# A change to a kernel

A Trainium2 kernel in raw Bass. Each change is traced through the code before it is run; then its result is given, and at the end why.

## The inputs

From the reference program:

~~~python
kernel_name = 'mk_adaln_d1_jaxref_r8_2682d9'
_drawn_inputs = setup_inputs
def setup_inputs(seed: int=0):
    np.random.seed(seed)
    _w = jnp.asarray
    def _L0_attn_setup():
        import jax, jax.numpy as jnp
        import numpy as np
        DIM_IN, DIM_K, DIM_V, NH = (128, 128, 128, 16)
        DK, DV = (DIM_K // NH, DIM_V // NH)
        key = jax.random.key(seed)
        kx, kq, kk, kv = jax.random.split(key, 4)
        x = jax.random.normal(kx, (4, 256, DIM_IN), dtype=jnp.float32)
        Wq = jax.random.normal(kq, (DIM_K, DIM_IN), dtype=jnp.float32) / np.sqrt(DIM_IN)
        Wk = jax.random.normal(kk, (DK, DIM_IN), dtype=jnp.float32) / np.sqrt(DIM_IN)
        Wv = jax.random.normal(kv, (DV, DIM_IN), dtype=jnp.float32) / np.sqrt(DIM_IN)
        return {'x': x, 'Wq': Wq, 'Wk': Wk, 'Wv': Wv}
    _L0_attn_in = _L0_attn_setup()
    def _L0_ffn_setup():
        import jax, jax.numpy as jnp
        import numpy as np
        TOP_K = 2
        key = jax.random.key(seed)
        ks = jax.random.split(key, 6)
        B, T, H, E, F = (2, 256, 128, 8, 512)
        s = 0.02
        return {'hidden_states': jax.random.normal(ks[0], (B, T, H), dtype=jnp.float32), 'router_w': jax.random.normal(ks[1], (E, H), dtype=jnp.float32) * s, 'w1': jax.random.normal(ks[2], (E, F, H), dtype=jnp.float32) * s, 'b1': jax.random.normal(ks[3], (E, F), dtype=jnp.float32) * s, 'w2': jax.random.normal(ks[4], (E, H, F), dtype=jnp.float32) * s, 'b2': jax.random.normal(ks[5], (E, H), dtype=jnp.float32) * s}
    _L0_ffn_in = _L0_ffn_setup()
    _L0_c = _w((lambda *s: np.random.randn(*s).astype(np.float32) * 0.05)(8, 128))
    _L0_wmod = _w((lambda *s: np.random.randn(*s).astype(np.float32) * 0.05)(128, 6 * 128) * 128 ** (-0.5))
    _d = {'L0_attn_x': _L0_attn_in['x'], 'L0_attn_Wq': _L0_attn_in['Wq'], 'L0_attn_Wk': _L0_attn_in['Wk'], 'L0_attn_Wv': _L0_attn_in['Wv'], 'L0_ffn_router_w': _L0_ffn_in['router_w'], 'L0_ffn_w1': _L0_ffn_in['w1'], 'L0_ffn_b1': _L0_ffn_in['b1'], 'L0_ffn_w2': _L0_ffn_in['w2'], 'L0_ffn_b2': _L0_ffn_in['b2'], 'L0_c': _L0_c, 'L0_wmod': _L0_wmod}
    _x0 = _d['L0_attn_x']
    _d['L0_attn_x'] = jax.random.normal(jax.random.fold_in(jax.random.key(seed), 1), (8, 512, 128), dtype=_x0.dtype)
    del _x0
    return _d
def setup_inputs(seed=0):
    import zlib
    import numpy as np
    out = dict(_drawn_inputs(seed))
    spreads = {}
    factors = {'L0_ffn_router_w': 6.366,
     'L0_ffn_w1': 6.052,
     'L0_ffn_b1': 8.0,
     'L0_ffn_w2': 5.951,
     'L0_ffn_b2': 8.0}
    for name, (base, spread) in spreads.items():
        noise = np.random.default_rng([zlib.crc32(name.encode()), seed]).standard_normal(out[name].shape)
        drawn = base * np.exp(spread * noise) if base else spread * noise
        out[name] = jnp.asarray(drawn.astype(out[name].dtype))
    for name, factor in factors.items():
        out[name] = (out[name] * factor).astype(out[name].dtype)
    return out
~~~

## The kernel

This version passes the check below. Parts that the changes do not touch are left out, as marked.

~~~python
import concourse.bass as bass
from concourse import mybir
from contextlib import ExitStack
FP32 = mybir.dt.float32
BF16 = mybir.dt.bfloat16
I32 = mybir.dt.int32
ALU = mybir.AluOpType
ACT = mybir.ActivationFunctionType
AX = mybir.AxisListType
B, S, D = 8, 512, 128
NH, DK = 16, 8
T = S // 128
NT = B * T
E, F = 8, 512
# ... lines 15 to 25 stand in the diff
    def link(self, ins):
        ins.then_inc(self.sem, 1)
        self.at = self.at + 1
        self.eng.wait_ge(self.sem, self.at)
        if self.passed:
            self.eng.sem_inc(self.passed, 1)
def split_in_three(own, whole, rest, part):
    own.link(own.eng.tensor_copy(part[:, 0, :], whole))
    own.link(own.eng.tensor_tensor(rest, whole, part[:, 0, :], ALU.subtract))
    own.link(own.eng.tensor_copy(part[:, 1, :], rest))
    own.link(own.eng.tensor_tensor(part[:, 2, :], rest, part[:, 1, :], ALU.subtract))
def adaln_block(nc, x, wq_t, wk_t, wv_t, router_t, w1_t, b1_t, w2_t, b2, c_t, wmod, constants, shift_rows, out):
# ... lines 38 to 45 stand in the diff
        def sb(name, shape, dt=FP32):
            return ctx.enter_context(nc.sbuf_tensor(name, shape, dt))
# ... lines 48 to 56 stand in the diff
        rw = sb("rw", [D, E])
        wm = sb("wm", [D, 6 * D])
# ... lines 59 to 65 stand in the diff
        silu_wide = sb("silu_wide", [D, B, 128])
        mod_col = sb("mod_col", [D, 2, B])
        mod_row = sb("mod_row", [128, B, 4, D])
        GA, SB, CB, GB = range(4)
        eps = sb("eps", [128, 1])
        zero = sb("zero", [128, 1])
        ps = ctx.enter_context(nc.psum_tensor("ps", [128, 8 * 512], FP32))
        def bank(n, count=1):
            return ps[:, 512 * n:512 * (n + count)]
        loaded = sem("loaded")
        x_loaded = sem("x_loaded")
        experts_loaded = sem("experts_loaded")
        passed = sem("passed")
        dve_own = sem("dve_own")
        act_own = sem("act_own")
        pool_own = sem("pool_own")
        silu_exp = sem("silu_exp")
        silu_done = sem("silu_done")
        col_done = sem("col_done")
        row_done = sem("row_done")
        const_set = sem("const_set")
# ... lines 87 to 92 stand in the diff
                eng.dma_start(cT[:], c_t).then_inc(loaded, 16)
                eng.dma_start(wm[:], wmod).then_inc(loaded, 16)
# ... lines 95 to 98 left out
                eng.dma_start(consts[:], constants).then_inc(loaded, 16)
                eng.dma_start(W1[:, :, 0:F], w1_t).then_inc(experts_loaded, 16)
# ... lines 101 to 123 stand in the diff
                own.link(eng.tensor_tensor(siluT[:], silu_den[:], cT[:], ALU.mult))
                eng.tensor_copy(silu_wide[:], siluT[:, :, None].to_broadcast([D, B, 128])).then_inc(silu_done, 1)
                eng.wait_ge(col_done, 1)
                eng.tensor_copy(mod_col[:, 1, :], bank(0)[:, 0:B]).then_inc(dve_own, 1)
                own.at += 1
                own.link(eng.tensor_scalar(mod_col[:, 0, :], bank(0)[:, B:2 * B], 1.0, None, ALU.add))
                for n, b in enumerate(ROW_ORDER):
                    eng.wait_ge(row_done, n + 1)
                    eng.tensor_copy(mod_row[:, b, :, :], bank(b)).then_inc(dve_own, 1)
# ... lines 133 to 145 left out
            def _(eng):
                eng.wait_ge(silu_done, 1)
                eng.wait_ge(loaded, SETUP)
                eng.matmul(bank(0)[:, 0:B], wm[:, 0:D], siluT[:], start=True, stop=True)
                eng.matmul(bank(0)[:, B:2 * B], wm[:, D:2 * D], siluT[:], start=True, stop=True).then_inc(col_done, 1)
                for b in ROW_ORDER:
                    if b == 0:
                        eng.wait_ge(dve_own, 5)
                    eng.matmul(bank(b), silu_wide[:, b, :], wm[:, 2 * D:6 * D], start=True, stop=True).then_inc(row_done, 1)
        with ExitStack() as c1:
            def sb1(name, shape, dt=FP32):
                return c1.enter_context(nc.sbuf_tensor(name, shape, dt))
            stats = [sb1(f"stats{p}", [128, T, 6]) for p in (0, 1)]
            mean_var = [sb1(f"mean_var{p}", [128, T, 2]) for p in (0, 1)]
            rstd = [sb1(f"rstd{p}", [128, T]) for p in (0, 1)]
            xn = [sb1(f"xn{p}", [128, T, D]) for p in (0, 1)]
# ... lines 162 to 169 left out
            LN_OPS = 2 * T + 2
            SPLIT_OPS = 8
            with nc.Block() as block:
                @block.vector
                def _(eng):
# ... lines 175 to 179 left out
                    def tile_of(b, t):
                        return X[:, bass.ds(b * T + t, 1), :].rearrange("p a d -> p (a d)")
# ... lines 182 to 213 left out
                def _(eng):
                    def root(i, p):
                        b = i * 2 + p
                        eng.wait_ge(ln_own, b * LN_OPS + 2 * T + 1)
                        nc.scalar.activation(rstd[p][:], rstd[p][:], ACT.Sqrt, bias=eps[:]).then_inc(std_done, 1)
                    def batch(i, p):
                        b = i * 2 + p
                        eng.wait_ge(xT_done, b + 1)
                        eng.wait_ge(proj_done, i * 2)
                        nc.scalar.activation(hT[p][:], bank(4 * p), ACT.Identity, bias=mod_col[:, 1, bass.ds(b, 1)],
                                             scale=mod_col[:, 0, bass.ds(b, 1)]).then_inc(hT_done, 1)
                        eng.wait_ge(proj_done, b + 1)
                        eng.wait_ge(split_own, i * (2 * SPLIT_OPS))
                        nc.scalar.copy(qk[p][:, 0, :], bank(4 * p + 1)).then_inc(qk_copied, 1)
                        nc.scalar.copy(qk[p][0:DK, 1, :], bank(4 * p + 2)[0:DK, :]).then_inc(qk_copied, 1)
# ... lines 229 to 234 left out
                def _(eng):
                    def batch(i, p):
# ... lines 237 to 239 left out
                        for t in range(T):
                            ins = eng.transpose(bank(4 * p)[:, 128 * t:128 * (t + 1)], xn[p][:, t, :], ident)
# ... lines 242 to 247 left out
                        for t in range(T):
                            ins = eng.matmul(bank(4 * p + 3)[:, DK * t:DK * (t + 1)], hT[p][:, 128 * t:128 * (t + 1)], wv[:],
# ... lines 250 to 255 left out
                def _(eng):
                    def batch(i, p):
                        b = i * 2 + p
                        own = Chain(eng, split_own, b * SPLIT_OPS, passed)
                        eng.wait_ge(qk_copied, b * 2 + 2)
                        eng.wait_ge(stored[p], i * 48)
                        eng.sem_inc(passed, 1)
                        for n, rows in ((0, D), (1, DK)):
                            split_in_three(own, qk[p][0:rows, n, :], rest[p][0:rows, n, :], parts[p][0:rows, n, :, :])
                    with eng.Fori(0, B // 2) as i:
                        batch(i, 0)
                        batch(i, 1)
# ... lines 268 to 284 left out
        with ExitStack() as c2:
            def sb2(name, shape, dt=FP32):
                return c2.enter_context(nc.sbuf_tensor(name, shape, dt))
            Q = [sb2(f"Q{p}", [128, NH, S], BF16) for p in (0, 1)]
            KM = [sb2(f"KM{p}", [128, S], BF16) for p in (0, 1)]
            KS = [sb2(f"KS{p}", [128, S], BF16) for p in (0, 1)]
            V = [sb2(f"V{p}", [128, T, QUAD]) for p in (0, 1)]
            P = [sb2(f"P{p}", [128, G, S]) for p in (0, 1)]
# ... lines 293 to 302 left out
            GP = 2 * NG
# ... lines 304 to 312 left out
                def _(eng):
                    for p in (0, 1):
                        eng.memset(Q[p][:], 0.0).then_inc(op_set, 1)
                        eng.memset(KM[p][:], 0.0).then_inc(op_set, 1)
                        eng.memset(KS[p][:], 0.0).then_inc(op_set, 1)
                @block.sync
                def _(eng):
                    eng.wait_ge(op_set, 6)
                    for p in (0, 1):
                        for blk in range(3):
                            eng.dma_start(KS[p][QUAD * blk + 24:QUAD * blk + 32, :], shift_rows).then_inc(op_set, 16)
                    eng.wait_ge(op_set, 6 + 6 * 16)
            with nc.Block() as block:
# ... lines 326 to 363 left out
                def _(eng):
# ... lines 365 to 399 left out
                    def turn(i, last):
                        ring = i * (GP * RING) + 2 * G * T + 1
                        for m in range(GP):
                            for s in range(T):
# ... lines 404 to 406 left out
                                ahead = not (last and m >= GP - 2)
# ... lines 408 to 434 left out
                def _(eng):
# ... lines 436 to 454 left out
                def _(eng):
# ... lines 456 to 502 left out
                def _(eng):
                    def split(n, m, ring):
# ... lines 505 to 507 left out
                        eng.sem_inc(passed, 1)
                        split_in_three(own, neg_max_T[m % 2][:], max_rest[m % 2][:], max_parts[m % 2])
                    def add(i, p):
# ... lines 511 to 513 left out
                        for t in range(T):
                            ga = mod_row[:, bass.ds(b, 1), GA, :].rearrange("p a d -> p (a d)")
                            eng.tensor_tensor(gated[:, t, :], att[p][:, t, :], ga, ALU.mult).then_inc(x1_own, 1)
                        eng.wait_ge(x1_own, b * X1_OPS + T)
                        x1 = X[:, bass.ds(b * T, T), :]
                        eng.tensor_tensor(x1, x1, gated[:], ALU.add).then_inc(x1_own, 1)
                        eng.wait_ge(x1_own, (b + 1) * X1_OPS)
                    def turn(i, last):
                        ring = i * (GP * RING) + 2 * G * T + 1
                        for m in range(GP):
# ... lines 524 to 530 left out
                            if m == NG:
                                add(i, 0)
                        add(i, 1)
                    split(0, 0, 2 * G * T)
# ... lines 535 to 575 stand in the diff
                        eng.tensor_copy(logits[:, bass.ds(b * T, T), :],
                                        bank(4 * p + 1)[:, 0:T * E].rearrange("p (t e) -> p t e", t=T)).then_inc(logit_out, 1)
# ... lines 578 to 581 left out
                        out_of_bank(i, 1)
                @block.gpsimd
# ... lines 584 to 627 stand in the diff
                            ins = eng.matmul(bank(4 * p + 1)[:, E * t:E * (t + 1)], hT[p][:, 128 * t:128 * (t + 1)], rw[:],
# ... lines 629 to 638 stand in the diff
                return c4.enter_context(nc.sbuf_tensor(name, shape, dt))
            best = sb4("best", [128, 2, NT])
            hot = sb4("hot", [128, 2, NT, E])
            masked = sb4("masked", [128, NT, E])
# ... lines 643 to 646 left out
            zeros = sb4("zeros", [128, NT])
# ... lines 648 to 651 left out
            tiles = sb4("tiles", [128, E])
            tiles_to = sb4("tiles_to", [128, E])
# ... lines 654 to 660 stand in the diff
            def over_tiles(a):
                return a[:, None, :].to_broadcast([128, NT, E])
            with nc.Block() as block:
                @block.vector
                def _(eng):
# ... lines 666 to 678 left out
                    eng.tensor_tensor(gap[:], best[:, 1, :], best[:, 0, :], ALU.subtract).then_inc(gap_done, 1)
# ... lines 680 to 694 left out
                    own.link(eng.tensor_tensor(work[:], work[:], total[:], ALU.subtract))
                    own.link(eng.tensor_tensor(work[:], work[:], bank(0)[:, 0:NT * E].rearrange("p (n e) -> p n e", e=E), ALU.add))
# ... lines 697 to 704 stand in the diff
                    own.link(eng.tensor_scalar(expert_f[:], expert_f[:], float(E - 1), None, ALU.min))
                    own.link(eng.tensor_copy(tile_expert[:], expert_f[:]))
                @block.scalar
                def _(eng):
                    eng.wait_ge(gap_done, 1)
                    nc.scalar.activation(share[:], gap[:], ACT.Exp, bias=zero[:]).then_inc(share_done, 1)
                @block.tensor
                def _(eng):
                    eng.wait_ge(top_own, 3 + 5 + 1 + 5 + 1)
# ... lines 714 to 902 stand in the diff
    import numpy as np
    from concourse import bacc
    from concourse.bass_utils import run_bass_kernel_spmd
    def laid(a, *axes):
        a = np.asarray(a)
# ... lines 908 to 919 stand in the diff
        "wk_t": laid(L0_attn_Wk, 1, 0),
        "wv_t": laid(L0_attn_Wv, 1, 0),
# ... lines 922 to 937 left out
~~~

## The check

Each version is built for the chip and then run in the instruction-level simulator with its race detector on. The run must end, and the outputs must be finite and agree with the reference within bounds. A version can fail by a data race, a semaphore race, a deadlock, NaN or inf, wrong values, a read of memory that it has not written, or a refusal by the build. The simulator fills memory that was never written with NaN and refuses most reads of bytes that still belong to an earlier tile.

## Change 1, to the kernel above

~~~diff
--- before.py
+++ after.py
@@ -15,11 +15,13 @@
 FC = F // 128
 TS = 256
 NST = (2 * B * S + E * (TS - 1)) // TS
+ROWS = NST * TS // 128
 G = 4
 NG = NH // G
 SCALE = DK ** -0.5
 EPS = 1e-5
 QUAD = 32
+CONSTS = 4 * 128 + E + 2 * NT + 1
 class Chain:
     def __init__(self, eng, sem, at=0, passed=None):
         self.eng, self.sem, self.at, self.passed = eng, sem, at, passed
@@ -38,8 +40,8 @@
     q_parts = nc.dram_tensor("q_parts", (B, 3, D, S), BF16, kind="Internal").ap()
     k_parts = nc.dram_tensor("k_parts", (B, 3 * DK, S), BF16, kind="Internal").ap()
     v_cols = nc.dram_tensor("v_cols", (B, 128, T * QUAD), FP32, kind="Internal").ap()
-    x_sorted = nc.dram_tensor("x_sorted", (NST * TS, D), FP32, kind="Internal").ap()
-    y_sorted = nc.dram_tensor("y_sorted", (NST * TS, D), FP32, kind="Internal").ap()
+    h_rows = nc.dram_tensor("h_rows", (B * S, D), FP32, kind="Internal").ap()
+    y_rows = nc.dram_tensor("y_rows", (2 * B * S + NST * TS, D), FP32, kind="Internal").ap()
     out_rows = out.rearrange("b s d -> (b s) d")
     ctx = ExitStack()
     with ctx:
@@ -48,9 +50,12 @@
         def sem(name):
             return ctx.enter_context(nc.semaphore(name))
         X = sb("X", [128, NT, D])
-        consts = sb("consts", [128, 3 * 128 + E + NST])
+        consts = sb("consts", [128, CONSTS])
         ident, before, ones = (consts[:, 128 * n:128 * (n + 1)] for n in range(3))
-        to_end, tile_number = consts[:, 3 * 128:3 * 128 + E], consts[:, 3 * 128 + E:]
+        line = consts[:, 384:512]
+        to_end, tile_number = consts[:, 512:512 + E], line[:, 0:NST]
+        number = consts[:, 512 + E:512 + E + 2 * NT].rearrange("p (n c) -> p n c", c=2)
+        past_end = consts[:, CONSTS - 1:]
         wq = sb("wq", [D, D])
         wk = sb("wk", [D, DK])
         wv = sb("wv", [D, DK])
@@ -59,7 +64,6 @@
         W1 = sb("W1", [128, E, F + FC])
         W2 = sb("W2", [128, E, FC, D])
         b2_row = sb("b2_row", [128, E, D])
-        zero_row = sb("zero_row", [128, D])
         cT = sb("cT", [D, B])
         siluT = sb("siluT", [D, B])
         silu_den = sb("silu_den", [D, B])
@@ -87,6 +91,18 @@
         guard_tmp = sb("guard_tmp", [128, 2, D * B])
         SETUP = 7 * 16
         ROW_ORDER = list(range(1, B)) + [0]
+        def one(tensor, n):
+            return tensor[:, bass.ds(n, 1), :].rearrange("p a d -> p (a d)")
+        def layer_stats(eng, stats, mean_var, rstd, own):
+            with eng.Fori(0, B) as b:
+                for t in range(T):
+                    eng.bn_stats(one(stats, b * T + t), one(X, b * T + t)).then_inc(own, 1)
+            eng.wait_ge(own, NT)
+            with eng.Fori(0, B) as b:
+                for t in range(T):
+                    eng.bn_aggr(one(mean_var, b * T + t), one(stats, b * T + t)).then_inc(own, 1)
+            eng.wait_ge(own, 2 * NT)
+            eng.tensor_copy(rstd[:], mean_var[:, :, 1]).then_inc(own, 1)
         with nc.Block() as block:
             @block.sync
             def _(eng):
@@ -101,23 +117,19 @@
                 eng.dma_start(W1[:, :, F:], b1_t).then_inc(experts_loaded, 16)
                 eng.dma_start(W2[:], w2_t).then_inc(experts_loaded, 16)
                 eng.dma_start(b2_row[:].rearrange("p e d -> p (e d)"), b2.rearrange("e d -> (e d)").partition_broadcast(128)).then_inc(experts_loaded, 16)
-                eng.wait_ge(const_set, 3)
-                eng.dma_start(x_sorted.rearrange("(p n) d -> p n d", p=128),
-                              zero_row[:, None, :].to_broadcast([128, NST * TS // 128, D])).then_inc(experts_loaded, 16)
                 eng.wait_ge(loaded, SETUP)
                 eng.wait_ge(x_loaded, 16)
             @block.scalar
             def _(eng):
                 eng.dma_start(X[:], x.rearrange("b (t p) d -> p (b t) d", p=128)).then_inc(x_loaded, 16)
                 eng.wait_ge(loaded, SETUP)
-                eng.wait_ge(const_set, 3)
+                eng.wait_ge(const_set, 2)
                 nc.scalar.activation(silu_den[:], cT[:], ACT.Exp, bias=zero[:], scale=-1.0).then_inc(silu_exp, 1)
             @block.vector
             def _(eng):
                 own = Chain(eng, dve_own)
                 eng.memset(eps[:], EPS).then_inc(const_set, 1)
                 eng.memset(zero[:], 0.0).then_inc(const_set, 1)
-                eng.memset(zero_row[:], 0.0).then_inc(const_set, 1)
                 eng.wait_ge(silu_exp, 1)
                 own.link(eng.tensor_scalar(silu_den[:], silu_den[:], 1.0, None, ALU.add))
                 own.link(eng.reciprocal(silu_den[:], silu_den[:]))
@@ -535,41 +547,35 @@
                     with eng.Fori(0, B // 2 - 1) as i:
                         turn(i, False)
                     turn(B // 2 - 1, True)
-        H2 = sb("H2", [128, NT, D])
         logits = sb("logits", [128, NT, E])
         with ExitStack() as c3:
             def sb3(name, shape, dt=FP32):
                 return c3.enter_context(nc.sbuf_tensor(name, shape, dt))
-            stats = [sb3(f"r_stats{p}", [128, T, 6]) for p in (0, 1)]
-            mean_var = [sb3(f"r_mean_var{p}", [128, T, 2]) for p in (0, 1)]
-            rstd = [sb3(f"r_rstd{p}", [128, T]) for p in (0, 1)]
+            stats = sb3("r_stats", [128, NT, 6])
+            mean_var = sb3("r_mean_var", [128, NT, 2])
+            rstd = sb3("r_rstd", [128, NT])
             xn = [sb3(f"r_xn{p}", [128, T, D]) for p in (0, 1)]
             hn = [sb3(f"r_hn{p}", [128, T, D]) for p in (0, 1)]
             hT = [sb3(f"r_hT{p}", [D, S]) for p in (0, 1)]
-            ln2_own, std2_done, xn2_done, xn_used, h2_kept, h2T_done, h2T_out, logit_done, logit_out = (
-                sem(n) for n in ("ln2_own", "std2_done", "xn2_done", "xn_used", "h2_kept", "h2T_done", "h2T_out", "logit_done", "logit_out"))
+            ln2_own, std2_done, xn2_done, xn_used, h2T_done, h2T_out, logit_done, logit_out = (
+                sem(n) for n in ("ln2_own", "std2_done", "xn2_done", "xn_used", "h2T_done", "h2T_out", "logit_done", "logit_out"))
+            h_stored = [sem(f"h_stored{p}") for p in (0, 1)]
             with nc.Block() as block:
                 @block.vector
                 def _(eng):
-                    def tile_of(b, t):
-                        return X[:, bass.ds(b * T + t, 1), :].rearrange("p a d -> p (a d)")
+                    layer_stats(eng, stats, mean_var, rstd, ln2_own)
+                    eng.wait_ge(std2_done, 1)
+                    eng.reciprocal(rstd[:], rstd[:]).then_inc(ln2_own, 1)
+                    eng.wait_ge(ln2_own, 2 * NT + 2)
                     def normalize(i, p):
                         b = i * 2 + p
-                        eng.wait_ge(xn_used, i * (2 * 2))
-                        for t in range(T):
-                            eng.bn_stats(stats[p][:, t, :], tile_of(b, t)).then_inc(ln2_own, 1)
-                        eng.wait_ge(ln2_own, b * LN_OPS + T)
-                        eng.sem_inc(passed, 1)
-                        for t in range(T):
-                            eng.bn_aggr(mean_var[p][:, t, :], stats[p][:, t, :]).then_inc(ln2_own, 1)
-                        eng.wait_ge(ln2_own, b * LN_OPS + 2 * T)
-                        eng.tensor_copy(rstd[p][:], mean_var[p][:, :, 1]).then_inc(ln2_own, 1)
-                        eng.wait_ge(std2_done, b + 1)
-                        eng.reciprocal(rstd[p][:], rstd[p][:]).then_inc(ln2_own, 1)
-                        eng.wait_ge(ln2_own, (b + 1) * LN_OPS)
-                        for t in range(T):
-                            eng.tensor_scalar(xn[p][:, t, :], tile_of(b, t), mean_var[p][:, t, 0:1], rstd[p][:, t:t + 1],
-                                              ALU.subtract, ALU.mult).then_inc(xn2_done, 1)
+                        eng.wait_ge(xn_used, i * 2)
+                        for t in range(T):
+                            eng.tensor_scalar(xn[p][:, t, :], one(X, b * T + t), one(mean_var, b * T + t)[:, 0:1],
+                                              rstd[:, bass.ds(b * T + t, 1)], ALU.subtract, ALU.mult).then_inc(xn2_done, 1)
+                        eng.wait_ge(xn2_done, b * (T + 1) + T)
+                        cb = mod_row[:, bass.ds(b, 1), CB, :].to_broadcast([128, T, D])
+                        eng.tensor_tensor(xn[p][:], xn[p][:], cb, ALU.mult).then_inc(xn2_done, 1)
                     def out_of_bank(i, p):
                         b = i * 2 + p
                         eng.wait_ge(logit_done, b + 1)
@@ -584,44 +590,48 @@
                 def _(eng):
                     def batch(i, p):
                         b = i * 2 + p
-                        cb = mod_row[:, bass.ds(b, 1), CB, :].to_broadcast([128, T, D])
                         sbias = mod_row[:, bass.ds(b, 1), SB, :].to_broadcast([128, T, D])
-                        eng.wait_ge(xn2_done, (b + 1) * T)
-                        eng.tensor_tensor(xn[p][:], xn[p][:], cb, ALU.mult).then_inc(xn_used, 1)
-                        eng.wait_ge(xn_used, b * 2 + 1)
+                        eng.wait_ge(xn2_done, (b + 1) * (T + 1))
                         eng.wait_ge(h2T_done, i * 2)
-                        eng.wait_ge(h2_kept, i * 2)
+                        eng.wait_ge(h_stored[p], i * 16)
                         eng.tensor_tensor(hn[p][:], xn[p][:], sbias, ALU.add).then_inc(xn_used, 1)
-                        eng.wait_ge(xn_used, b * 2 + 2)
-                        eng.sem_inc(passed, 1)
-                        eng.tensor_copy(H2[:, bass.ds(b * T, T), :], hn[p][:]).then_inc(h2_kept, 1)
                     with eng.Fori(0, B // 2) as i:
                         batch(i, 0)
                         batch(i, 1)
+                @block.sync
+                def _(eng):
+                    def batch(i, p):
+                        b = i * 2 + p
+                        eng.wait_ge(xn_used, b + 1)
+                        eng.dma_start(h_rows[bass.ds(b * S, S), :].rearrange("(t p) d -> p t d", p=128), hn[p][:]).then_inc(h_stored[p], 16)
+                    with eng.Fori(0, B // 2) as i:
+                        batch(i, 0)
+                        batch(i, 1)
+                    for p in (0, 1):
+                        eng.wait_ge(h_stored[p], B // 2 * 16)
                 @block.scalar
                 def _(eng):
-                    def root(i, p):
-                        eng.wait_ge(ln2_own, (i * 2 + p) * LN_OPS + 2 * T + 1)
-                        nc.scalar.activation(rstd[p][:], rstd[p][:], ACT.Sqrt, bias=eps[:]).then_inc(std2_done, 1)
                     def batch(i, p):
                         b = i * 2 + p
                         eng.wait_ge(h2T_done, b + 1)
                         eng.wait_ge(logit_done, i * 2)
                         nc.scalar.copy(hT[p][:], bank(4 * p)).then_inc(h2T_out, 1)
-                    with eng.Fori(0, B // 2) as i:
-                        root(i, 0)
-                        root(i, 1)
+                    eng.wait_ge(ln2_own, 2 * NT + 1)
+                    nc.scalar.activation(rstd[:], rstd[:], ACT.Sqrt, bias=eps[:]).then_inc(std2_done, 1)
+                    with eng.Fori(0, B // 2) as i:
                         batch(i, 0)
                         batch(i, 1)
                 @block.tensor
                 def _(eng):
-                    def batch(i, p):
-                        b = i * 2 + p
-                        eng.wait_ge(xn_used, b * 2 + 2)
+                    def turn_rows(i, p):
+                        b = i * 2 + p
+                        eng.wait_ge(xn_used, b + 1)
                         eng.wait_ge(h2T_out, i * 2)
                         for t in range(T):
                             ins = eng.transpose(bank(4 * p)[:, 128 * t:128 * (t + 1)], hn[p][:, t, :], ident)
                         ins.then_inc(h2T_done, 1)
+                    def route(i, p):
+                        b = i * 2 + p
                         eng.wait_ge(h2T_out, b + 1)
                         eng.wait_ge(logit_out, i * 2)
                         for t in range(T):
@@ -629,10 +639,13 @@
                                              start=True, stop=True)
                         ins.then_inc(logit_done, 1)
                     with eng.Fori(0, B // 2) as i:
-                        batch(i, 0)
-                        batch(i, 1)
+                        turn_rows(i, 0)
+                        turn_rows(i, 1)
+                        route(i, 0)
+                        route(i, 1)
         weight = sb("weight", [128, NT, 2])
-        place = sb("place", [128, NT, 2], I32)
+        from_row = sb("from_row", [128, ROWS], I32)
+        to_row = sb("to_row", [128, ROWS], I32)
         tile_expert = sb("tile_expert", [1, NST], I32)
         with ExitStack() as c4:
             def sb4(name, shape, dt=FP32):
@@ -654,7 +667,15 @@
             base = sb4("base", [128, E])
             beyond = sb4("beyond", [1, NST, E])
             expert_f = sb4("expert_f", [1, NST])
-            place_f = sb4("place_f", [128, NT, 2])
+            place = sb4("place", [128, NT, 2])
+            place_i = sb4("place_i", [128, NT, 2], I32)
+            high = sb4("high", [128, NT, 2])
+            is_low = [sb4(f"is_low{n}", [128, 128]) for n in (0, 1)]
+            is_high = [sb4(f"is_high{n}", [128, ROWS]) for n in (0, 1)]
+            found = sb4("found", [128, ROWS])
+            empty = sb4("empty", [128, ROWS])
+            beside = sb4("beside", [128, ROWS])
+            marks_made, marks_used = sem("marks_made"), sem("marks_used")
             top_own, gap_done, share_done, ranks_done = (sem(n) for n in ("top_own", "gap_done", "share_done", "ranks_done"))
             def over_experts(a):
                 return a[:, :, None].to_broadcast([128, NT, E])
@@ -697,8 +718,30 @@
                     own.link(eng.tensor_tensor(work[:], work[:], over_tiles(base[:]), ALU.add))
                     for n in range(2):
                         own.link(eng.tensor_tensor(masked[:], hot[:, n, :, :], work[:], ALU.mult))
-                        own.link(eng.tensor_reduce(place_f[:, :, n], masked[:], AX.X, ALU.add))
-                    own.link(eng.tensor_copy(place[:], place_f[:]))
+                        own.link(eng.tensor_reduce(place[:, :, n], masked[:], AX.X, ALU.add))
+                    own.link(eng.tensor_copy(place_i[:], place[:]))
+                    own.link(eng.tensor_scalar(place_i[:], place_i[:], 7, None, ALU.logical_shift_right))
+                    own.link(eng.tensor_copy(high[:], place_i[:]))
+                    own.link(eng.scalar_tensor_tensor(place[:], high[:], -128.0, place[:], ALU.mult, ALU.add))
+                    def marks(t, n):
+                        eng.wait_ge(marks_used, t * 2 if isinstance(t, int) else t * 2)
+                        eng.tensor_scalar(is_low[n][:], line[:, 0:128], one(place, t)[:, n:n + 1], one(number, t)[:, n:n + 1],
+                                          ALU.is_equal, ALU.mult).then_inc(marks_made, 1)
+                        eng.tensor_scalar(is_high[n][:], line[:, 0:ROWS], one(high, t)[:, n:n + 1], None,
+                                          ALU.is_equal).then_inc(marks_made, 1)
+                    for n in range(2):
+                        marks(0, n)
+                    with eng.Fori(1, NT) as t:
+                        for n in range(2):
+                            marks(t, n)
+                    eng.wait_ge(marks_used, NT * 2)
+                    own.link(eng.tensor_copy(found[:], bank(2)[:, 0:ROWS]))
+                    own.link(eng.tensor_scalar(empty[:], found[:], 0.0, None, ALU.is_equal))
+                    own.link(eng.tensor_scalar(beside[:], line[:, 0:ROWS], 128.0, past_end, ALU.mult, ALU.add))
+                    own.link(eng.tensor_tensor(empty[:], empty[:], beside[:], ALU.mult))
+                    own.link(eng.scalar_tensor_tensor(to_row[:], found[:], -1.0, empty[:], ALU.add, ALU.add))
+                    own.link(eng.tensor_scalar(from_row[:], found[:], 1.0, -1.0, ALU.max, ALU.add))
+                    own.link(eng.tensor_scalar(from_row[:], from_row[:], 1, None, ALU.logical_shift_right))
                     own.link(eng.tensor_tensor(beyond[:], tile_number[0:1, :, None].to_broadcast([1, NST, E]),
                                                tiles_to[0:1, None, :].to_broadcast([1, NST, E]), ALU.is_ge))
                     own.link(eng.tensor_reduce(expert_f[:], beyond[:], AX.X, ALU.add))
@@ -714,189 +757,191 @@
                     flat = chosen[:].rearrange("p n e -> p (n e)")
                     eng.matmul(bank(0)[:, 0:NT * E], before, flat, start=True, stop=True).then_inc(ranks_done, 1)
                     eng.matmul(bank(1)[:, 0:NT * E], ones, flat, start=True, stop=True).then_inc(ranks_done, 1)
-        row_s = [sb(f"row_s{p}", [128, D]) for p in (0, 1)]
-        place_s = [sb(f"place_s{p}", [128, 2], I32) for p in (0, 1)]
-        row_ready, row_sent = sem("row_ready"), [sem(f"row_sent{p}") for p in (0, 1)]
-        with nc.Block() as block:
-            @block.vector
-            def _(eng):
-                with eng.Fori(0, NT // 2) as i:
-                    for p in (0, 1):
-                        eng.wait_ge(row_sent[p], i * 32)
-                        eng.tensor_copy(row_s[p][:], H2[:, bass.ds(i * 2 + p, 1), :].rearrange("p a d -> p (a d)")).then_inc(row_ready, 1)
-                        eng.tensor_copy(place_s[p][:], place[:, bass.ds(i * 2 + p, 1), :].rearrange("p a d -> p (a d)")).then_inc(row_ready, 1)
-            @block.gpsimd
-            def _(eng):
-                eng.wait_ge(experts_loaded, 5 * 16)
-                with eng.Fori(0, NT // 2) as i:
-                    for p in (0, 1):
-                        eng.wait_ge(row_ready, (i * 2 + p) * 2 + 2)
-                        eng.sem_inc(passed, 1)
+                    def add_marks(t, n, first, final):
+                        eng.wait_ge(marks_made, t * 4 + 2 * n + 2)
+                        eng.matmul(bank(2)[:, 0:ROWS], is_low[n][:], is_high[n][:], start=first, stop=final).then_inc(marks_used, 1)
+                    for n in range(2):
+                        add_marks(0, n, n == 0, False)
+                    with eng.Fori(1, NT - 1) as t:
                         for n in range(2):
-                            eng.indirect_dma_start(x_sorted, bass.IndirectOffsetOnAxis(ap=place_s[p][:, n:n + 1], axis=0),
-                                                   row_s[p][:], None).then_inc(row_sent[p], 16)
-                for p in (0, 1):
-                    eng.wait_ge(row_sent[p], NT // 2 * 32)
+                            add_marks(t, n, False, False)
+                    for n in range(2):
+                        add_marks(NT - 1, n, False, n == 1)
         with ExitStack() as c5:
             def sb5(name, shape, dt=FP32):
                 return c5.enter_context(nc.sbuf_tensor(name, shape, dt))
             HALVES = TS // 128
             xs = [sb5(f"xs{p}", [128, HALVES, D]) for p in (0, 1)]
             xsT = [sb5(f"xsT{p}", [D, TS]) for p in (0, 1)]
+            from_now = [sb5(f"from_now{p}", [128, HALVES], I32) for p in (0, 1)]
+            to_now = [sb5(f"to_now{p}", [128, HALVES], I32) for p in (0, 1)]
             w1_now = [sb5(f"w1_now{p}", [128, F + FC]) for p in (0, 1)]
             hid = [sb5(f"hid{p}", [128, FC, TS]) for p in (0, 1)]
             ys = [sb5(f"ys{p}", [128, HALVES, D]) for p in (0, 1)]
-            xs_loaded = [sem(f"xs_loaded{p}") for p in (0, 1)]
-            ys_stored = [sem(f"ys_stored{p}") for p in (0, 1)]
-            w_copied, xsT_done, xsT_out, up_done, gelu_done, down_done, y_out = (
-                sem(n) for n in ("w_copied", "xsT_done", "xsT_out", "up_done", "gelu_done", "down_done", "y_out"))
-            TURNS = (NST - 1) // 2
-            def parity_turns(eng, tile):
-                with eng.Fori(0, TURNS) as i:
-                    tile(i, 0)
-                    tile(i, 1)
-                tile(TURNS, 0)
+            gathered = [sem(f"gathered{p}") for p in (0, 1)]
+            scattered = [sem(f"scattered{p}") for p in (0, 1)]
+            from_ready, w_copied, xsT_done, xsT_out, up_done, gelu_done, down_done, y_out = (
+                sem(n) for n in ("from_ready", "w_copied", "xsT_done", "xsT_out", "up_done", "gelu_done", "down_done", "y_out"))
+            def pipeline(eng, lead, stages):
+                for t in range(-lead, 0):
+                    for stage, ahead in stages:
+                        if t + ahead >= 0:
+                            stage((t + ahead) // 2, (t + ahead) % 2)
+                turns = (NST - max(ahead for _, ahead in stages)) // 2
+                with eng.Fori(0, turns) as i:
+                    for p in (0, 1):
+                        for stage, ahead in stages:
+                            stage(i + (p + ahead) // 2, (p + ahead) % 2)
+                for t in range(2 * turns, NST):
+                    for stage, ahead in stages:
+                        if t + ahead < NST:
+                            stage((t + ahead) // 2, (t + ahead) % 2)
+            def expert_of(eng, t):
+                return eng.value_load(tile_expert[0:1, bass.ds(t, 1)], min_val=0, max_val=E - 1)
             def up_bank(p, c):
                 return bank(2 * p + c // 2)[:, TS * (c % 2):TS * (c % 2 + 1)]
             with nc.Block() as block:
-                @block.sync
-                def _(eng):
-                    def load(i, p):
+                @block.gpsimd
+                def _(eng):
+                    def gather(i, p):
+                        eng.wait_ge(from_ready, i * 2 + p + 1)
                         eng.wait_ge(xsT_done, i * 2)
-                        eng.dma_start(xs[p][:], x_sorted[bass.ds((i * 2 + p) * TS, TS), :].rearrange("(a q) d -> q a d", q=128)
-                                      ).then_inc(xs_loaded[p], 16)
-                    parity_turns(eng, load)
-                @block.gpsimd
-                def _(eng):
-                    def store(i, p):
-                        eng.wait_ge(y_out, i * 2 + p + 1)
-                        eng.dma_start(y_sorted[bass.ds((i * 2 + p) * TS, TS), :].rearrange("(a q) d -> q a d", q=128), ys[p][:]
-                                      ).then_inc(ys_stored[p], 16)
-                    parity_turns(eng, store)
-                    eng.wait_ge(ys_stored[0], (TURNS + 1) * 16)
-                    eng.wait_ge(ys_stored[1], TURNS * 16)
+                        eng.sem_inc(passed, 1)
+                        for a in range(HALVES):
+                            eng.indirect_dma_start(xs[p][:, a, :], None, h_rows,
+                                                   bass.IndirectOffsetOnAxis(ap=from_now[p][:, a:a + 1], axis=0)).then_inc(gathered[p], 16)
+                    def scatter(i, p):
+                        eng.wait_ge(y_out, (i * 2 + p + 1) * 2)
+                        eng.sem_inc(passed, 1)
+                        for a in range(HALVES):
+                            eng.indirect_dma_start(y_rows, bass.IndirectOffsetOnAxis(ap=to_now[p][:, a:a + 1], axis=0),
+                                                   ys[p][:, a, :], None).then_inc(scattered[p], 16)
+                    pipeline(eng, 4, [(scatter, 0), (gather, 4)])
+                    eng.wait_ge(scattered[0], (NST + 1) // 2 * (16 * HALVES))
+                    eng.wait_ge(scattered[1], NST // 2 * (16 * HALVES))
                 @block.vector
                 def _(eng):
-                    def first(i, p):
-                        t = i * 2 + p
-                        e = eng.value_load(tile_expert[0:1, bass.ds(t, 1)], min_val=0, max_val=E - 1)
+                    def where_from(i, p):
+                        eng.wait_ge(gathered[p], i * (16 * HALVES))
+                        eng.tensor_copy(from_now[p][:], from_row[:, bass.ds((i * 2 + p) * HALVES, HALVES)]).then_inc(from_ready, 1)
+                    def weights(i, p):
+                        e = expert_of(eng, i * 2 + p)
                         eng.wait_ge(up_done, i * 2)
                         eng.wait_ge(gelu_done, i * (2 * FC))
-                        eng.tensor_copy(w1_now[p][:], W1[:, bass.ds(e, 1), :].rearrange("p a f -> p (a f)")).then_inc(w_copied, 1)
-                        eng.wait_ge(xsT_done, t + 1)
+                        eng.tensor_copy(w1_now[p][:], one(W1, e)).then_inc(w_copied, 1)
+                    def transposed(i, p):
+                        eng.wait_ge(xsT_done, i * 2 + p + 1)
+                        eng.wait_ge(up_done, i * 2)
                         eng.tensor_copy(xsT[p][:], bank(4 + p)[:, 0:TS]).then_inc(xsT_out, 1)
-                    def second(i, p):
+                    def results(i, p):
                         t = i * 2 + p
-                        e = eng.value_load(tile_expert[0:1, bass.ds(t, 1)], min_val=0, max_val=E - 1)
+                        e = expert_of(eng, t)
+                        eng.wait_ge(scattered[p], i * (16 * HALVES))
+                        eng.tensor_copy(to_now[p][:], to_row[:, bass.ds(t * HALVES, HALVES)]).then_inc(y_out, 1)
                         eng.wait_ge(down_done, t + 1)
-                        eng.wait_ge(ys_stored[p], i * 16)
                         eng.tensor_tensor(ys[p][:], bank(6 + p)[:, 0:HALVES * D].rearrange("q (a d) -> q a d", a=HALVES),
                                           b2_row[:, bass.ds(e, 1), :].to_broadcast([128, HALVES, D]), ALU.add).then_inc(y_out, 1)
-                    first(0, 0)
-                    with eng.Fori(0, TURNS) as i:
-                        first(i, 1)
-                        second(i, 0)
-                        first(i + 1, 0)
-                        second(i, 1)
-                    second(TURNS, 0)
+                    pipeline(eng, 4, [(where_from, 4), (weights, 1), (transposed, 2), (results, 0)])
                 @block.scalar
                 def _(eng):
                     def gelu(i, p):
                         t = i * 2 + p
                         eng.wait_ge(down_done, i * 2)
                         for c in range(FC):
-                            eng.wait_ge(up_done, t * FC + (c | 1) + 1)
+                            eng.wait_ge(up_done, t * 2 + c // 2 + 1)
                             nc.scalar.activation(hid[p][:, c, :], up_bank(p, c), ACT.Gelu,
                                                  bias=w1_now[p][:, F + c:F + c + 1]).then_inc(gelu_done, 1)
-                    parity_turns(eng, gelu)
+                    pipeline(eng, 0, [(gelu, 0)])
                 @block.tensor
                 def _(eng):
-                    def up(i, p):
-                        t = i * 2 + p
-                        eng.wait_ge(xs_loaded[p], (i + 1) * 16)
+                    def turn_rows(i, p):
+                        eng.wait_ge(gathered[p], (i + 1) * (16 * HALVES))
                         eng.wait_ge(xsT_out, i * 2)
                         for a in range(HALVES):
                             ins = eng.transpose(bank(4 + p)[:, 128 * a:128 * (a + 1)], xs[p][:, a, :], ident)
                         ins.then_inc(xsT_done, 1)
+                    def up(i, p):
+                        t = i * 2 + p
                         eng.wait_ge(w_copied, t + 1)
                         eng.wait_ge(xsT_out, t + 1)
                         eng.wait_ge(gelu_done, i * (2 * FC))
                         for c in range(FC):
-                            eng.matmul(up_bank(p, c), w1_now[p][:, 128 * c:128 * (c + 1)], xsT[p][:], start=True, stop=True
-                                       ).then_inc(up_done, 1)
+                            ins = eng.matmul(up_bank(p, c), w1_now[p][:, 128 * c:128 * (c + 1)], xsT[p][:], start=True, stop=True)
+                            if c % 2:
+                                ins.then_inc(up_done, 1)
                     def down(i, p):
                         t = i * 2 + p
-                        e = eng.value_load(tile_expert[0:1, bass.ds(t, 1)], min_val=0, max_val=E - 1)
+                        e = expert_of(eng, t)
                         eng.wait_ge(gelu_done, (t + 1) * FC)
-                        eng.wait_ge(y_out, i * 2)
+                        eng.wait_ge(y_out, i * 4)
                         for a in range(HALVES):
                             for c in range(FC):
                                 ins = eng.matmul(bank(6 + p)[:, D * a:D * (a + 1)], hid[p][:, c, 128 * a:128 * (a + 1)],
                                                  W2[:, bass.ds(e, 1), c, :].rearrange("p a d -> p (a d)"),
                                                  start=(c == 0), stop=(c == FC - 1))
                         ins.then_inc(down_done, 1)
-                    up(0, 0)
-                    with eng.Fori(0, TURNS) as i:
-                        up(i, 1)
-                        down(i, 0)
-                        up(i + 1, 0)
-                        down(i, 1)
-                    down(TURNS, 0)
+                    pipeline(eng, 2, [(turn_rows, 2), (up, 1), (down, 0)])
         with ExitStack() as c6:
             def sb6(name, shape, dt=FP32):
                 return c6.enter_context(nc.sbuf_tensor(name, shape, dt))
-            place_g = [sb6(f"place_g{p}", [128, 2], I32) for p in (0, 1)]
-            weight_g = [sb6(f"weight_g{p}", [128, 2]) for p in (0, 1)]
-            y = [sb6(f"y{p}", [128, 2, D]) for p in (0, 1)]
-            res = [sb6(f"res{p}", [128, D]) for p in (0, 1)]
-            place_ready, mix_own = sem("place_ready"), sem("mix_own")
+            y = [sb6(f"y{p}", [128, T, 2, D]) for p in (0, 1)]
+            first = [sb6(f"first{p}", [128, T, D]) for p in (0, 1)]
+            res = [sb6(f"res{p}", [128, T, D]) for p in (0, 1)]
+            first_done, mix_own = sem("first_done"), sem("mix_own")
             y_loaded = [sem(f"y_loaded{p}") for p in (0, 1)]
             out_stored = [sem(f"out_stored{p}") for p in (0, 1)]
-            MIX_OPS = 4
+            MIX_OPS = T + 2
             with nc.Block() as block:
+                @block.sync
+                def _(eng):
+                    def load(i, p):
+                        b = i * 2 + p
+                        eng.wait_ge(mix_own, i * (2 * MIX_OPS))
+                        eng.dma_start(y[p][:], y_rows[bass.ds(b * (2 * S), 2 * S), :].rearrange("(t p n) d -> p t n d", p=128, n=2)
+                                      ).then_inc(y_loaded[p], 16)
+                    with eng.Fori(0, B // 2) as i:
+                        load(i, 0)
+                        load(i, 1)
+                @block.scalar
+                def _(eng):
+                    def batch(i, p):
+                        b = i * 2 + p
+                        eng.wait_ge(y_loaded[p], (i + 1) * 16)
+                        eng.wait_ge(mix_own, i * (2 * MIX_OPS))
+                        for t in range(T):
+                            nc.scalar.activation(first[p][:, t, :], y[p][:, t, 0, :], ACT.Copy,
+                                                 scale=one(weight, b * T + t)[:, 0:1]).then_inc(first_done, 1)
+                    with eng.Fori(0, B // 2) as i:
+                        batch(i, 0)
+                        batch(i, 1)
                 @block.vector
                 def _(eng):
-                    def ready(i, p):
-                        eng.wait_ge(y_loaded[p], i * 32)
-                        eng.tensor_copy(place_g[p][:], place[:, bass.ds(i * 2 + p, 1), :].rearrange("p a d -> p (a d)")).then_inc(place_ready, 1)
                     def mix(i, p):
-                        n = i * 2 + p
-                        own = Chain(eng, mix_own, n * MIX_OPS)
-                        w = weight[:, bass.ds(n, 1), :].rearrange("p a d -> p (a d)")
-                        gb = mod_row[:, bass.ds(i // (T // 2), 1), GB, :].rearrange("p a d -> p (a d)")
-                        eng.wait_ge(y_loaded[p], (i + 1) * 32)
+                        b = i * 2 + p
+                        eng.wait_ge(first_done, (b + 1) * T)
                         eng.wait_ge(out_stored[p], i * 16)
-                        own.link(eng.tensor_scalar(res[p][:], y[p][:, 0, :], w[:, 0:1], None, ALU.mult))
-                        own.link(eng.scalar_tensor_tensor(res[p][:], y[p][:, 1, :], w[:, 1:2], res[p][:], ALU.mult, ALU.add))
-                        own.link(eng.tensor_tensor(res[p][:], res[p][:], gb, ALU.mult))
-                        own.link(eng.tensor_tensor(res[p][:], res[p][:], X[:, bass.ds(n, 1), :].rearrange("p a d -> p (a d)"), ALU.add))
-                    ready(0, 0)
-                    ready(0, 1)
-                    with eng.Fori(0, NT // 2 - 1) as i:
+                        for t in range(T):
+                            eng.scalar_tensor_tensor(res[p][:, t, :], y[p][:, t, 1, :], one(weight, b * T + t)[:, 1:2],
+                                                     first[p][:, t, :], ALU.mult, ALU.add).then_inc(mix_own, 1)
+                        eng.wait_ge(mix_own, b * MIX_OPS + T)
+                        gb = mod_row[:, bass.ds(b, 1), GB, :].to_broadcast([128, T, D])
+                        eng.tensor_tensor(res[p][:], res[p][:], gb, ALU.mult).then_inc(mix_own, 1)
+                        eng.wait_ge(mix_own, b * MIX_OPS + T + 1)
+                        eng.tensor_tensor(res[p][:], res[p][:], X[:, bass.ds(b * T, T), :], ALU.add).then_inc(mix_own, 1)
+                    with eng.Fori(0, B // 2) as i:
                         mix(i, 0)
-                        ready(i + 1, 0)
                         mix(i, 1)
-                        ready(i + 1, 1)
-                    mix(NT // 2 - 1, 0)
-                    mix(NT // 2 - 1, 1)
                 @block.gpsimd
                 def _(eng):
-                    with eng.Fori(0, NT // 2) as i:
-                        for p in (0, 1):
-                            eng.wait_ge(place_ready, i * 2 + p + 1)
-                            eng.wait_ge(mix_own, i * (2 * MIX_OPS))
-                            eng.sem_inc(passed, 1)
-                            for n in range(2):
-                                eng.indirect_dma_start(y[p][:, n, :], None, y_sorted,
-                                                       bass.IndirectOffsetOnAxis(ap=place_g[p][:, n:n + 1], axis=0)).then_inc(y_loaded[p], 16)
-                @block.sync
-                def _(eng):
-                    with eng.Fori(0, NT // 2) as i:
-                        for p in (0, 1):
-                            eng.wait_ge(mix_own, (i * 2 + p + 1) * MIX_OPS)
-                            eng.dma_start(out_rows[bass.ds((i * 2 + p) * 128, 128), :], res[p][:]).then_inc(out_stored[p], 16)
+                    def store(i, p):
+                        b = i * 2 + p
+                        eng.wait_ge(mix_own, (b + 1) * MIX_OPS)
+                        eng.dma_start(out_rows[bass.ds(b * S, S), :].rearrange("(t p) d -> p t d", p=128), res[p][:]).then_inc(out_stored[p], 16)
+                    with eng.Fori(0, B // 2) as i:
+                        store(i, 0)
+                        store(i, 1)
                     for p in (0, 1):
-                        eng.wait_ge(out_stored[p], NT // 2 * 16)
+                        eng.wait_ge(out_stored[p], B // 2 * 16)
 def kernel(L0_attn_x, L0_attn_Wq, L0_attn_Wk, L0_attn_Wv, L0_ffn_router_w, L0_ffn_w1, L0_ffn_b1, L0_ffn_w2, L0_ffn_b2,
            L0_c, L0_wmod):
     import ml_dtypes
@@ -908,12 +953,15 @@
         return np.ascontiguousarray(a.transpose(axes) if axes else a)
     shift_rows = np.zeros((DK, S), ml_dtypes.bfloat16)
     shift_rows[0] = 1
-    constants = np.zeros((128, 3 * 128 + E + NST), np.float32)
+    constants = np.zeros((128, CONSTS), np.float32)
     constants[:, 0:128] = np.eye(128)
     constants[:, 128:256] = np.triu(np.ones((128, 128)), 1)
     constants[:, 256:384] = 1
-    constants[:, 384:384 + E] = np.arange(-E, 0)
-    constants[:, 384 + E:] = np.arange(NST)
+    constants[:, 384:512] = np.arange(128)
+    constants[:, 512:512 + E] = np.arange(-E, 0)
+    number = 2 * (128 * np.arange(NT)[None, :, None] + np.arange(128)[:, None, None]) + np.arange(2) + 1
+    constants[:, 512 + E:512 + E + 2 * NT] = number.reshape(128, 2 * NT)
+    constants[:, -1] = 2 * B * S + 1 + np.arange(128)
     arrays = {
         "x": laid(L0_attn_x),
         "wq_t": laid(L0_attn_Wq, 1, 0),
~~~

### Trace

1. Hunks, in order.
- Constants: NT = 32, T = 4, NST = (8192 + 2040)//256 = 39, ROWS = 78, CONSTS = 512 + 8 + 64 + 1 = 585.
- DRAM: `h_rows` [4096, 128] and `y_rows` [8192 + 9984 = 18176, 128] replace `x_sorted` and `y_sorted`.
- `consts` gains `line`, `number` and `past_end`. `zero_row`, its memset and its DMA go, and the `const_set` wait becomes 2.
- New helpers `one` and `layer_stats`.
- c3: statistics for all tiles at once, the CB multiply moves to the vector engine, `hn` is stored to `h_rows` on `h_stored[p]`, and the tensor work splits into `turn_rows` and `route`.
- c4: `from_row`, `to_row`, one-hot marks, accumulation in bank 2, `marks_made`, `marks_used`.
- c5: gather and scatter by index, `pipeline`, `up_done` now counted twice per tile, `y_out` twice per tile.
- c6: batch-wide mix with `first`, `first_done`, MIX_OPS = 6.
- Host constants are filled in.

2. Setup. Two memsets remain and the scalar engine waits `const_set` 2, so the count matches. The removed block held `eng.wait_ge(experts_loaded, 5 * 16)`, the only printed wait on that semaphore. It covered the DMAs into `W1` (two), `W2` and `b2_row`. The setup sync engine ends on `loaded` and `x_loaded` only.

3. c3, vector.
- `ln2_own` reaches 32 after the stats, 64 after the aggregates and 65 after the copy. Sqrt waits 65, the reciprocal waits `std2_done` and gives 66, and the wait is `2 * NT + 2` = 66.
- `xn2_done` gains 5 per batch. For b = 3 the inner wait is 19 and gpsimd waits 20.
- `xn[p]` is rewritten after `xn_used >= i*2`. At i = 1, p = 1 the value 2 covers batch 1's read. At p = 0 it covers batch 0's read as well. Closed.

4. c3, the rest.
- `hn[p]` is rewritten after `h2T_done >= i*2` and `h_stored[p] >= i*16`, which cover both readers.
- Tensor order is turn 0, turn 1, route 0, route 1. `turn_rows(i,1)` needs `xn_used` 2i+2, which needs normalize(i,1). The printed tail `out_of_bank(i, 1)` suggests both normalizes come first, but the loop lines are left out.
- Banks 0/4 take the transposes and 1/5 the logits, so the two parities stay apart.
- The sync engine waits both `h_stored` to 64 before the block ends, so the gathers see `h_rows` written.

5. c4, marks. The wait is `marks_used >= t*2`. At t = 1, n = 1 the value 2 means matmuls (0,0) and (0,1) are done, so `is_low[1]` is free. The matmul for (t,n) waits `t*4 + 2n + 2`: (0,0) waits 2, (0,1) waits 4 and (31,1) waits 128, the total. The vector engine reads bank 2 after 64. Bank 2 is separate from the banks 0 and 1 it reads earlier. `start=first` holds only on (0,0), so there is one group.

6. Indices. `found[low, high]` = 2·token + n + 1, at most 8192, exact in fp32.
- Filled slot: `to_row` = 2·token + n and `from_row` = token.
- Empty slot: `from_row` = 0, and `to_row` = 128r + 8193 + p − 1, at most 9856 + 8192 + 127 = 18175, inside 18176 rows and unique.
- Every row below 8192 is written once, and c6 reads only those. Its `(t p n)` layout matches `number`.
- Column t·2 + a of `from_row` is rows 256t + 128a + q, which is tile t.

7. `pipeline` counts. With largest ahead 4, turns = 17, so the loop covers t 0–33 and the tail 34–38. With ahead 2, turns = 18. With ahead 0, turns = 19 and the tail is tile 38. Every stage visits tiles 0–38 once.

8. Deadlock in the prologue?
- gpsimd order: g0..g3, s0, g4.
- Vector order: wf0, wf1, wf2, tr0, wf3, w0, tr1, then wf4, w1, tr2, r0.
- Tensor order: T0, T1, U0, T2, U1, D0.
- wf2 waits `gathered[0]` 32, met by g0. g2 waits `xsT_done` 2, met by T0 and T1, which need only g0 and g1.
- wf4 waits `gathered[0]` 64, met by g2. w1 waits 0.
- tr2 waits `xsT_done` 3, and T2 needs U0 issued and `xsT_out` 2. Both come from w0, tr0 and tr1. r0 needs D0, which needs U1, w1 and gelu 0.
- In steady state wf(t+4) needs g(t+2), which follows s(t−2), which needs r(t−2), earlier on the vector engine. No cycle forms.

9. `up_done` with 2 per tile. The wait `i * 2` in `weights` was kept, and `transposed` waits for the same value. Does `transposed` still guard `xsT[p]` against up(u−2)?
- Tile u = 2i + p needs `up_done` ≥ 2(u−1). The wait is 2i.
- u = 2: needs 2, waits 2. u = 3: needs 4, waits 2. The vector engine has just passed weights(2), with `gelu_done` ≥ 8, meaning gelu 1 is done, which waited `up_done` 4. Closed.
- u = 4: needs 6 (up 2), waits 4. Weights(3) has i = 1 and waits `gelu_done` 8, which gives only `up_done` 4. The preceding results(1) waited `down_done` 2. The tensor order at t = 1 is T3, U2, D1, so D1 follows U2. The Trainium skill, "TensorE: Matmul & The Clock Gate", states that matmuls start and end in program order. U2 is therefore complete.
- In general tr(t+2) follows r(t−1), and D(t−1) follows U(t). The wait `xsT_done` ≥ t+3 also covers it, since T(t+2) follows U(t). Closed.
- `w1_now[p]` is guarded by `gelu_done >= 8i`, which covers gelu(u−2) and hence up(u−2).

10. Other c5 buffers.
- `xs[p]`: `xsT_done >= 2i` covers T(u−2).
- `to_now` and `ys`: `scattered[p] >= 32i`.
- Bank 6+p: `y_out >= 4i` covers r(u−2).
- gelu for c = 0 waits 2t+1, the whole bank 2p.
- Each gather pair is waited only at multiples of 32, and the next pair on p is issued after `from_ready`, which follows the full earlier count.
- Final waits are 20·32 and 19·32, matching 20 and 19 tiles.

11. Expert weights. `weights` reads `one(W1, e)`, `down` reads `W2` and `results` reads `b2_row`. Which line orders these after their DMAs? In the passing version gpsimd waited `experts_loaded` 80 in the block before c5. The new c5 text is printed whole and has no such wait on any engine, and neither do the printed c3 and c4 lines. The old count of 80 included the zero fill, so an unchanged hidden wait at 80 could not be met by the four remaining DMAs, and no hunk adjusts one. The Trainium skill, "DMA: Bandwidth & Descriptors", states that only a DMA's full completion count shows its data has landed, and that completion is not FIFO per issuing engine. The waits on `loaded` and on the later `h_stored` DMAs therefore do not cover these loads. The first read, `tensor_copy(w1_now[0], one(W1, e))`, has no ordering edge to the writes of `W1`.

12. c6. `mix_own` gains 6 per batch. The load and `first[p]` wait 12i, which covers batch b−2. The mix waits `first_done` (b+1)·4, which follows `y_loaded`. `res[p]` waits `out_stored`. The store waits (b+1)·6. Closed.

13. Legality. `logical_shift_right` on I32 stands in the added lines, and register-offset pointer scalars are new. The Trainium skill does not say that the build refuses them. The shift amount as an immediate carries some risk of a refusal or wrong values.

14. Weighing. Counts, indices and pipeline order close. The lost `experts_loaded` wait leaves the `W1`, `W2` and `b2_row` reads unordered on every schedule, although the data will have landed in time. A build refusal is possible but not shown by any line. The forecast is a data race at the first `W1` read in c5.

Verdict before the run: it fails with a data race (chance of passing: 22 in 100).

### Result

The version passed the check.

## Why change 1 passed

A near version failed with a data race:

~~~text
RaceCondition: Single-core race (core 0)
WRITE(y_rows) without proper synchronization with prior op WRITE(y_rows) that updates scattered0 to 272, but this WRITE only waited on scattered0 >= 256. Both are SDMA packets (numbered per (queue, engine) ring, over the whole run, in the order their producers registered them): prior is packet #72 on SWDGE queue 0 (qPoolDynamic) engine 0; current is packet #73 on SWDGE queue 0 (qPoolDynamic) engine 0: same ring (engine 0), but no packet from #72 up to (not including) #73 carries DMB or WB, and a bit on the later packet itself orders nothing before it. Remedy: DMB or WB on the earlier packet (o [cut]
[cut]
~~~

From that version to this one:

~~~diff
--- before.py
+++ after.py
@@ -42,5 +42,5 @@
     v_cols = nc.dram_tensor("v_cols", (B, 128, T * QUAD), FP32, kind="Internal").ap()
     h_rows = nc.dram_tensor("h_rows", (B * S, D), FP32, kind="Internal").ap()
-    y_rows = nc.dram_tensor("y_rows", (2 * B * S + 128, D), FP32, kind="Internal").ap()
+    y_rows = nc.dram_tensor("y_rows", (2 * B * S + NST * TS, D), FP32, kind="Internal").ap()
     out_rows = out.rearrange("b s d -> (b s) d")
     ctx = ExitStack()
@@ -675,4 +675,5 @@
             found = sb4("found", [128, ROWS])
             empty = sb4("empty", [128, ROWS])
+            beside = sb4("beside", [128, ROWS])
             marks_made, marks_used = sem("marks_made"), sem("marks_used")
             top_own, gap_done, share_done, ranks_done = (sem(n) for n in ("top_own", "gap_done", "share_done", "ranks_done"))
@@ -737,5 +738,6 @@
                     own.link(eng.tensor_copy(found[:], bank(2)[:, 0:ROWS]))
                     own.link(eng.tensor_scalar(empty[:], found[:], 0.0, None, ALU.is_equal))
-                    own.link(eng.tensor_scalar(empty[:], empty[:], past_end, None, ALU.mult))
+                    own.link(eng.tensor_scalar(beside[:], line[:, 0:ROWS], 128.0, past_end, ALU.mult, ALU.add))
+                    own.link(eng.tensor_tensor(empty[:], empty[:], beside[:], ALU.mult))
                     own.link(eng.scalar_tensor_tensor(to_row[:], found[:], -1.0, empty[:], ALU.add, ALU.add))
                     own.link(eng.tensor_scalar(from_row[:], found[:], 1.0, -1.0, ALU.max, ALU.add))
~~~

The tightest place is the scatter. `scatter` issues two `indirect_dma_start` calls into `y_rows` with no wait between them, so all destination rows must differ.

In the near version `empty * past_end` sent every empty slot of partition q to row 8192 + q, whatever its column. The message shows a write that waited only on `scattered0 >= 256` against one that raises it to 272. Since 256 = 8·32, this is likely the pair a = 0 and a = 1 of tile 16, both with an empty slot in one partition. The rule is in the message: two writes to one row by packets on one ring are unordered without DMB or WB, unless the earlier one is known complete, as by a wait on its semaphore count. The Trainium skill, "DMA: Bandwidth & Descriptors", agrees.

The line `tensor_scalar(beside[:], line[:, 0:ROWS], 128.0, past_end, ALU.mult, ALU.add)` adds 128·column. Rows become 8192 + 128r + q, all distinct and at most 18175, inside the 18176 rows of `2 * B * S + NST * TS`.

The printed lines have no `experts_loaded` wait, yet no race was reported. The likely cover is `eng.wait_ge(h_stored[p], B // 2 * 16)`. Those 128-partition stores follow the weight loads on the sync queue and use all 16 engines. The same page says rings are consumed in order and each engine's increment lands only after its earlier writes. On the chip: not run.

The trace in hindsight. Step 11 went wrong: "The waits on `loaded` and on the later `h_stored` DMAs therefore do not cover these loads." It applied "not FIFO per issuing engine" without checking the case behind it, a later DMA on one engine against an earlier one on sixteen.

The printed code shows the opposite case. `W1`, `W2` and `b2_row` load under `@block.sync`. The `h_rows` stores are issued later under `@block.sync`, with 128 as the outer dimension on both sides, so k = 16, and they are waited to the full 64 before c3 ends. Each engine's strongly ordered increment then trails its share of the weight loads. The remark on `loaded` holds, since the printed `loaded` DMAs come earlier.

Step 14 inherited the error with "unordered on every schedule". Step 6 proved the rows unique, which is the real safeguard, but never tied this to the unwaited pair in `scatter`. Step 13 called register-offset pointer scalars new, which is false: the version before already passed `w[:, 0:1]`, cut from `weight[:, bass.ds(n, 1), :]` inside a loop, to `tensor_scalar`, and `mod_col[:, 1, bass.ds(b, 1)]` as an activation bias. The counts in steps 3, 5, 7, 9 and 10 recount correctly.

To carry over. When a change drops the wait on a load's semaphore, check for a later 16-engine DMA from the same queue that is waited to its full count before the first read, before calling it a race. When indirect scatters are in flight with no wait between them, check that padding slots get distinct rows across the DMAs, not only within one.
